# Causal rotary attention with residual, followed by a mixture-of-experts feed-forward layer

A Trainium2 kernel in raw Bass, and a series of changes to it. Each change is traced through the code, then its result is given.

Each engine has a `Queue` of instructions; a token that some later instruction needs adds one to that engine's semaphore, and `play` emits the waits before each instruction. `step` interleaves the stages for eight blocks of two 128-row tiles: norm, transpose, projection, rotary embedding and three-way bf16 splitting in front, two score passes with a row maximum between them, and the output projection, norms and routing behind. Some PSUM banks are handed out by `place` from a ring, with `readers` holding the evacuations that must finish before a bank is written again. Afterwards ten experts, two shared and eight routed, run in chunks of gate, up and down matmuls on float32 values split into two `F32R` parts, and `ACC` collects their weighted sum. Waits on tokens and on DMA semaphores are the only order between engines, and also the declared order between dependent instructions of one engine.

## The inputs

The reference program's inputs, by name, type and shape:

~~~text
L0_attn_x: float32 [8, 256, 256]
L0_attn_Wq: float32 [256, 256]
L0_attn_Wk: float32 [256, 64]
L0_attn_Wv: float32 [256, 64]
L0_attn_Wo: float32 [256, 256]
L0_attn_b_out: float32 [256]
L0_ffn_w_router: float32 [8, 256]
L0_ffn_wg: float32 [8, 640, 256]
L0_ffn_wu: float32 [8, 640, 256]
L0_ffn_wd: float32 [8, 256, 640]
L0_ffn_sg: float32 [2, 640, 256]
L0_ffn_su: float32 [2, 640, 256]
L0_ffn_sd: float32 [2, 256, 640]
~~~

## The kernel

This version passes the check below.

~~~python
from contextlib import ExitStack
import concourse.bass as bass
from concourse import mybir
F32 = mybir.dt.float32
F32R = mybir.dt.float32r
BF16 = mybir.dt.bfloat16
F16 = mybir.dt.float16
ALU = mybir.AluOpType
ACT = mybir.ActivationFunctionType
AXX = mybir.AxisListType.X
P = 128
NB = 8
NT = 16
NG = 8
NE = 8
NX = 10
IC = 5
TG = 4
EPS = 1e-5
LEAD = 7
TB = 4
SCALE = 8 ** -0.5
class Token:
    def __init__(self, sem, value=None):
        self.sem, self.value, self.wanted = sem, value, False
class Queue:
    def __init__(self, sem):
        self.sem, self.items = sem, []
    def __call__(self, after, what):
        token = Token(self.sem)
        for t in after:
            if t is not None:
                t.wanted = True
        self.items.append((after, what, token))
        return token
    def dma(self, after, out, in_, sem, count):
        for t in after:
            if t is not None:
                t.wanted = True
        self.items.append((after, lambda e: e.dma_start(out, in_).then_inc(sem, 16), None))
        return Token(sem, 16 * count)
    def count(self):
        n = 0
        for _, _, token in self.items:
            if token is not None and token.wanted:
                n += 1
                token.value = n
    def play(self, eng):
        seen = {}
        for after, what, token in self.items:
            need = {}
            for t in after:
                if t is not None:
                    need[t.sem] = max(need.get(t.sem, 0), t.value)
            for sem, value in need.items():
                if seen.get(sem, 0) < value:
                    eng.wait_ge(sem, value)
                    seen[sem] = value
            if what is None:
                continue
            ins = what(eng)
            if token is not None and token.wanted:
                ins.then_inc(self.sem, 1)
def build(nc, x, wqkv, wo, bout, wr, wffn, rope, cf32, cbf, out):
    ctx = ExitStack()
    with ctx:
        def sem(name):
            return ctx.enter_context(nc.semaphore(name))
        def sb(name, shape, dt, stack=ctx):
            return stack.enter_context(nc.sbuf_tensor(name, shape, dt))
        pe, act, dve, pool, sp = (Queue(sem(n)) for n in ("s_pe", "s_act", "s_dve", "s_pool", "s_sp"))
        PS = ctx.enter_context(nc.psum_tensor("PS", [P, 4096], F32))
        def bank(b, lo=0, hi=512):
            return PS[:, 512 * b + lo:512 * b + hi]
        X1 = sb("X1", [P, NT, 256], F32)
        XH = sb("XH", [P, 2, NT * P], F32R)
        XL = sb("XL", [P, 2, NT * P], F32R)
        RAW = sb("RAW", [P, 3840], F32)
        BN = sb("BN", [P, 48, 6], F32)
        MV = sb("MV", [P, 48, 2], F32)
        VE = sb("VE", [P, 48], F32)
        RS = sb("RS", [P, 48], F32)
        mhalf = sb("mhalf", [P, 1], F32)
        CF = sb("CF", [P, 192], F32)
        identf = CF[:, 0:128]
        LT = CF[:, 128:192]
        ES = sb("ES", [P, NT, NE], F32)
        CMB = sb("CMB", [P, NT, NE], F32)
        CTX = sb("CTX", [P, 2, 2, 256], F32)
        CTT = sb("CTT", [P, 2, 256], F32)
        YY = sb("YY", [P, 2, 256], F32)
        BO = sb("BO", [P, 256], F32)
        WO = sb("WO", [P, 2, 256], F32)
        WRF = sb("WRF", [P, 16], F32)
        WRH = sb("WRH", [P, 16], F32R)
        WRL = sb("WRL", [P, 16], F32R)
        att = ExitStack()
        def ab(name, shape, dt):
            return sb(name, shape, dt, att)
        QT = ab("QT", [P, 3, 16, 256], BF16)
        KAB = ab("KAB", [P, 3, NG, 2, 256], BF16)
        QC = ab("QC", [P, 2, 32, 64], BF16)
        KC = ab("KC", [P, 2, NG, 2, 64], BF16)
        VP = ab("VP", [P, 4, 2, NG, 25], BF16)
        NMT = ab("NMT", [48, 2, 256], BF16)
        NM = ab("NM", [P, 2, 2, 16], F32)
        NR = ab("NR", [P, 2, 16], F32)
        NBF = ab("NBF", [P, 2, 48], BF16)
        PF = ab("PF", [P, 2, 1536], F32)
        PH = ab("PH", [P, 3, 1536], F16)
        PL = ab("PL", [P, 3, 1536], F16)
        WQ = ab("WQ", [P, 2, 384], F32)
        CB = ab("CB", [P, 3 * 128], BF16)
        ident = CB[:, 0:128]
        maskn = CB[:, 128:256]
        maskt = CB[:, 256:384]
        ROPE = ab("ROPE", [P, 2, 16], F32)
        XN = ab("XN", [P, 2, 256], F32)
        XNT = ab("XNT", [P, 2, 256], F32)
        RQ = ab("RQ", [P, 2, 384], F32)
        RA = ab("RA", [P, 2, 320], F32)
        RB = ab("RB", [P, 2, 320], F32)
        RR = ab("RR", [P, 2, 320], F32)
        RT = ab("RT", [P, 2, 320], F32)
        VR = ab("VR", [P, 2, 64], F32)
        CS = ab("CS", [P, 128], F32)
        RC = ab("RC", [P, 16], F32)
        att.close()
        ACC = sb("ACC", [P, NT, 256], F32)
        WH = [sb(f"WH{n}", [P, 3840], F32R) for n in range(2)]
        WL = [sb(f"WL{n}", [P, 3840], F32R) for n in range(2)]
        SS = sb("SS", [P, 2, 512], F32)
        HF = sb("HF", [P, 2, 512], F32)
        HH = sb("HH", [P, 4, 512], F32R)
        HL = sb("HL", [P, 4, 512], F32R)
        RK = sb("RK", [P, 3, 1024], F32)
        SG = sb("SG", [P, 3, 128], F32)
        SM = sb("SM", [P, 2, 16], F32)
        def mm(after, o, l, r, start, stop=True):
            return pe(after, lambda e: e.matmul(o, l, r, start=start, stop=stop, skip_group_check=True))
        def tr(after, o, i, idn):
            return pe(after, lambda e: e.transpose(o, i, idn))
        def actv(after, o, i, func=ACT.Copy, scale=1.0):
            return act(after, lambda e: e.activation(o, i, func, scale=scale))
        def cp(after, o, i):
            return dve(after, lambda e: e.tensor_copy(o, i))
        def tt(after, o, a, b, op):
            return dve(after, lambda e: e.tensor_tensor(o, a, b, op))
        def ts(after, o, i, s1, s2, op0, op1):
            return dve(after, lambda e: e.tensor_scalar(o, i, s1, s2, op0, op1))
        def wide(mask, k):
            return mask.unsqueeze(1).broadcast_to([P, k, 128])
        st = {}
        d_x = [sp.dma([], X1[:, 2 * b:2 * b + 2, :],
                      x[256 * b:256 * b + 256, :].rearrange("(t p) d -> p t d", p=P), sem(f"d_x{b}"), 1)
               for b in range(1)]
        d_cf = act.dma([], CF[:, :], cf32, sem("d_cf"), 1)
        d_wq = act.dma([], WQ[:, :, :], wqkv.rearrange("(k p) n -> p k n", p=P), sem("d_wq"), 1)
        d_rp = sp.dma([], ROPE[:, :, :], rope, sem("d_rp"), 1)
        d_cb = sp.dma([], CB[:, :].bitcast(mybir.dt.uint16), cbf, sem("d_cb"), 1)
        d_x += [sp.dma([], X1[:, 2 * b:2 * b + 2, :],
                       x[256 * b:256 * b + 256, :].rearrange("(t p) d -> p t d", p=P), sem(f"d_x{b}"), 1)
                for b in range(1, NB)]
        d_wo = sp.dma([], WO[:, :, :], wo.rearrange("(k p) n -> p k n", p=P), sem("d_wo"), 1)
        d_bo = sp.dma([], BO[:, :], bout, sem("d_bo"), 1)
        d_wr = sp.dma([], WRF[:, :], wr, sem("d_wr"), 1)
        s_nm = [sem(f"d_nm{k}") for k in range(6)]
        s_raw = sem("d_raw")
        def load_expert(e, after):
            return sp.dma(after, RAW[:, :], wffn[e], s_raw, e + 1)
        raw = load_expert(0, [])
        z_mh = pool([], lambda e: e.memset(mhalf[:, :], -0.5))
        z_qc = pool([], lambda e: e.memset(QC[:, :, :, 48:64], 0.0))
        z_kc = pool([], lambda e: e.memset(KC[:, :, :, :, 48:64], 0.0))
        z_one = pool([z_kc], lambda e: e.memset(KC[:, :, :, :, 48:51], 1.0))
        z_vp = pool([], lambda e: e.memset(VP[:, :, :, :, 24:25], 1.0))
        def clear(u, after):
            z = KAB[:, u, :, :, :].bitcast(F32)
            a = pool([after], lambda e: e.memset(z[64:128, :, 0, :], 0.0))
            st["z", u] = st["z"] = pool([a], lambda e: e.memset(z[0:64, :, 1, :], 0.0))
        def stats(after, src, i):
            a = dve(after, lambda e: e.bn_stats(BN[:, i, :], src))
            b = dve([a], lambda e: e.bn_aggr(MV[:, i, :], BN[:, i, :]))
            c = ts([b], VE[:, i:i + 1], MV[:, i, 1:2], EPS, None, ALU.add, ALU.bypass)
            return pool([c, z_mh, st.get("z")], lambda e: e.tensor_tensor(RS[:, i:i + 1], VE[:, i:i + 1], mhalf[:, :], ALU.pow))
        def normed(after, o, src, i):
            return ts(after, o, src, MV[:, i, 0:1], RS[:, i:i + 1], ALU.subtract, ALU.mult)
        ring = [3, 4, 5, 7]
        readers = {b: [] for b in range(8)}
        turn = [0]
        def place():
            b = ring[turn[0] % len(ring)]
            turn[0] += 1
            return b
        def front_stats(i):
            st["xs", i] = stats([d_x[i // 2]], X1[:, i, :], i)
            if i in (1, 3, 5):
                clear(i // 2, st["xs", i])
        def front_norm(i):
            st["xn", i] = normed([st["xs", i], st.get(("xnr", i - 2))], XN[:, i % 2, :], X1[:, i, :], i)
        def front_turn(i):
            c = place()
            for k in range(2):
                t = tr([st["xn", i], d_cf] + readers[c], bank(c, 128 * k, 128 * k + 128),
                       XN[:, i % 2, 128 * k:128 * k + 128], identf)
            st["xnr", i] = t
            e = actv([t, st.get(("qkv", i - 2))], XNT[:, i % 2, :], bank(c, 0, 256))
            readers[c] = [e]
            st["xnt", i] = e
        def front_qkv(i):
            c = place()
            for k in range(2):
                t = mm([st["xnt", i], d_wq] + readers[c], bank(c, 0, 384), XNT[:, i % 2, 128 * k:128 * k + 128],
                       WQ[:, k, :], k == 0, k == 1)
            st["qkv", i] = t
            e = actv([t, st.get(("rqr", i - 2))], RQ[:, i % 2, :], bank(c, 0, 384))
            readers[c] = [e]
            st["rq", i] = e
        def parts_of(i):
            T = i % 2
            r = RQ[:, T, :]
            return (T, r, VP[:, (i // 2) % 4, T, :, :], r[:, 320:384].rearrange("p (h d) -> p h d", d=8),
                    VR[:, i % 2, :].rearrange("p (h d) -> p h d", d=8),
                    RR[:, i % 2, :].rearrange("p (h d) -> p h d", d=8), RT[:, i % 2, :].rearrange("p (h d) -> p h d", d=8),
                    QC[:, T, :, :].rearrange("p h (s d) -> p h s d", d=8),
                    KC[:, T, :, :, :].rearrange("p h u (s d) -> p h u s d", d=8)[:, :, 0, :, :])
        def front_rope(i):
            T, r, vb, v, vr, R, Rt, Q, K = parts_of(i)
            qk = r[:, 0:320].rearrange("p (h d) -> p h d", d=8)
            C = ROPE[:, T, 0:8].unsqueeze(1).broadcast_to([P, 40, 8])
            S = ROPE[:, T, 8:16].unsqueeze(1).broadcast_to([P, 40, 8])
            rb = RB[:, i % 2, :].rearrange("p (h d) -> p h d", d=8)
            a1 = tt([st["rq", i], d_rp], RA[:, i % 2, :].rearrange("p (h d) -> p h d", d=8), qk, C, ALU.mult)
            a2 = tt([], rb[:, :, 0:4], qk[:, :, 4:8], S[:, :, 0:4], ALU.mult)
            a3 = tt([], rb[:, :, 4:8], qk[:, :, 0:4], S[:, :, 4:8], ALU.mult)
            st["a3", i] = a3
            st["v1", i] = cp([st.get(("pv", i // 2 - 4)), z_vp], vb[:, :, 0:8], v)
        def front_first(i):
            T, r, vb, v, vr, R, Rt, Q, K = parts_of(i)
            a4 = tt([st["a3", i]], RR[:, i % 2, :], RA[:, i % 2, :], RB[:, i % 2, :], ALU.add)
            st["v2", i] = tt([st["v1", i]], vr, v, vb[:, :, 0:8], ALU.subtract)
            st["q1", i] = cp([a4, z_qc, z_one, st.get(("qtr", i - 2))], Q[:, :, 0:3, :],
                             R[:, 0:32, :].unsqueeze(2).broadcast_to([P, 32, 3, 8]))
        def front_second(i):
            T, r, vb, v, vr, R, Rt, Q, K = parts_of(i)
            cp([st.get(("ktr", i - 2))], K[:, :, 0:4:3, :], R[:, 32:40, :].unsqueeze(2).broadcast_to([P, 8, 2, 8]))
            k1 = cp([], K[:, :, 5, :], R[:, 32:40, :])
            v3 = cp([st["v2", i]], vb[:, :, 8:16], vr)
            st["q2", i] = tt([st["q1", i]], Rt[:, 0:32, :], R[:, 0:32, :], Q[:, :, 0, :], ALU.subtract)
            st["k2", i] = tt([k1], Rt[:, 32:40, :], R[:, 32:40, :], K[:, :, 0, :], ALU.subtract)
            v4 = tt([v3], vb[:, :, 16:24], vr, vb[:, :, 8:16], ALU.subtract)
            st["rqr", i] = v4
            st["v", i] = v4
        def front_third(i):
            T, r, vb, v, vr, R, Rt, Q, K = parts_of(i)
            q3 = cp([st["q2", i]], Q[:, :, 3:5, :], Rt[:, 0:32, :].unsqueeze(2).broadcast_to([P, 32, 2, 8]))
            k3 = cp([st["k2", i]], K[:, :, 1:5:3, :], Rt[:, 32:40, :].unsqueeze(2).broadcast_to([P, 8, 2, 8]))
            st["q4", i] = tt([q3], Q[:, :, 5, :], Rt[:, 0:32, :], Q[:, :, 3, :], ALU.subtract)
            k4 = tt([k3], K[:, :, 2, :], Rt[:, 32:40, :], K[:, :, 1, :], ALU.subtract)
            st["k5", i] = cp([k4], KC[:, T, :, 1, :], KC[:, T, :, 0, :])
        def spread_q(i, m):
            b, T = i // 2, i % 2
            c = place()
            o = bank(c).bitcast(BF16)
            for n in range(8):
                p = 8 * m + n
                t = tr([st["q4", i], d_cb] + readers[c], o[:, 128 * n:128 * n + 128],
                       QC[:, T, 2 * p:2 * p + 2, :].rearrange("p h d -> p (h d)"), ident)
            if m == 1:
                st["qtr", i] = t
            e = actv([t, st.get(("p2", 8 * (b - 2) - 1))], QT[:, b % 3, 8 * m:8 * m + 8, 128 * T:128 * T + 128],
                     o.rearrange("p (n t) -> p n t", t=128))
            readers[c] = [e]
            st["qt", i] = e
        def spread_k(i):
            b, T = i // 2, i % 2
            c = place()
            o = bank(c).bitcast(BF16)
            for n in range(NG):
                t = tr([st["k5", i], d_cb] + readers[c], o[:, 128 * n:128 * n + 128],
                       KC[:, T, n, :, :].rearrange("p u d -> p (u d)"), ident)
            st["ktr", i] = t
            kv = o.rearrange("p (n t) -> p n t", t=128)
            old = st.get(("p2", 8 * (b - 2) - 1))
            actv([t, old, st["z", b % 3]], KAB[0:64, b % 3, :, 0, 128 * T:128 * T + 128], kv[0:64])
            e = actv([], KAB[64:128, b % 3, :, 1, 128 * T:128 * T + 128], kv[64:128])
            readers[c] = [e]
            st["kt", i] = e
        def pass1(n):
            b, g = n // 8, n % 8
            u = b % 3
            h, q = n // 4 % 2, n % 4
            w = [st["qt", 2 * b + 1], st["kt", 2 * b + 1]]
            c = place()
            mm(w + readers[c], bank(c).rearrange("p (a t) -> p a t", a=4), ident, wide(maskn, 4), True, False)
            for j in range(2):
                t = mm([], bank(c, 256 * j, 256 * j + 256), QT[:, u, 2 * g + j, 0:128],
                       KAB[:, u, g, :, 0:128], False)
            readers[c] = [most([t, st.get(("nmr", n // 4 - 2))], NM[:, h, 0, 4 * q:4 * q + 4],
                               bank(c).rearrange("p (h t) -> p h t", t=128))]
            for j in range(2):
                c = place()
                o = bank(c).rearrange("p (a t) -> p a t", a=2)
                mm(readers[c], o[:, :, 128:256], ident, wide(maskn, 2), True, False)
                t = mm([], bank(c), QT[:, u, 2 * g + j, 128:256],
                       KAB[:, u, g, :, :].rearrange("p a t -> p (a t)"), False)
                r = most([t], NM[:, h, 1, 4 * q + 2 * j:4 * q + 2 * j + 2], o)
                readers[c] = [r]
            st["p1", n] = r
        def most(after, o, i):
            return dve(after, lambda e: e.tensor_reduce(o, i, AXX, ALU.max, negate=True))
        def neg_parts(m):
            src = NM[:, m % 2, :, :].rearrange("p t (i a) -> p t a i", a=2)
            nb = NBF[:, :, :].rearrange("p t (a s i) -> p t a s i", a=2, s=3)
            nr = NR[:, :, :].rearrange("p t (a i) -> p t a i", a=2)
            a = cp([st["p1", 4 * m + 3], st.get(("nbt", m - 1))], nb[:, :, :, 0, :], src)
            b = tt([a], nr, src, nb[:, :, :, 0, :], ALU.subtract)
            st["nmr", m] = b
            c = cp([b], nb[:, :, :, 1, :], nr)
            st["nb", m] = tt([c], nb[:, :, :, 2, :], nr, nb[:, :, :, 1, :], ALU.subtract)
        def neg_turn(m):
            c = place()
            o = bank(c, 0, 128).bitcast(BF16)
            for T in range(2):
                t = tr([st["nb", m]] + readers[c], o[0:48, 128 * T:128 * T + 128], NBF[:, T, :], ident)
            st["nbt", m] = t
            e = actv([t, st.get(("nmt", m - 2))], NMT[:, m % 2, :], o[0:48, :])
            readers[c] = [e]
            b, h = m // 2, m % 2
            for a in range(2):
                for s in range(3):
                    k = 3 * a + s
                    r = sp.dma([e, st.get(("p2", 4 * (m - 1)))],
                               QT[64 * a + 48 + s:64 * a + 49 + s, b % 3, 8 * h:8 * h + 8, :],
                               NMT[24 * a + 8 * s:24 * a + 8 * s + 8, m % 2, :], s_nm[k], m + 1)
                    st["row", m, k] = r
            st["nmt", m] = r
        def pass2(n):
            b, g = n // 8, n % 8
            u = b % 3
            w = readers[0] + [st["row", n // 4, k] for k in range(6)]
            for a in range(2):
                o = bank(a).rearrange("p (j t) -> p j t", j=2)
                mm(w, o[:, :, 0:128], ident, wide(maskt, 2), True, False)
                w = []
                mm([], o, KAB[:, u, g, a, 0:128], QT[:, u, 2 * g:2 * g + 2, :], False)
            o = bank(2).rearrange("p (a j t) -> p a j t", a=2, j=2)
            mm([], bank(2).rearrange("p (a t) -> p a t", a=4), ident, wide(maskt, 4), True, False)
            for a in range(2):
                t = mm([], o[:, a, :, :], KAB[:, u, g, a, 128:256], QT[:, u, 2 * g:2 * g + 2, 128:256], False)
            st["p2", n] = t
            pf, ph, pl = PF[:, n % 2, :], PH[:, n % 3, :], PL[:, n % 3, :]
            e = actv([t, st.get(("lo", n - 2)), st.get(("hi", n - 2))], pf, PS[:, 0:1536], ACT.Exp, SCALE)
            readers[0] = [e]
            st["e", n] = e
        def parts(n):
            pf, ph, pl = PF[:, n % 2, :], PH[:, n % 3, :], PL[:, n % 3, :]
            h = actv([st["e", n], st.get(("pvg", n - 3))], ph, pf)
            st["hi", n] = h
            st["lo", n] = pool([h], lambda e: e.tensor_tensor(pl, pf, ph, ALU.subtract))
        def weigh(n):
            b, g = n // 8, n % 8
            vp = VP[:, b % 4, :, g, :]
            w = [st["hi", n], st["lo", n], st["v", 2 * b], st["v", 2 * b + 1]]
            if g % 2 == 0:
                w.append(st.get(("flush", n - 1)))
            for h4 in range(4):
                j, a = h4 // 2, h4 % 2
                c = 512 * a + 256 * j
                d = 1024 + 256 * a + 128 * j
                for T in range(2):
                    o = bank(6, 200 * T + 100 * (g % 2) + 25 * h4, 200 * T + 100 * (g % 2) + 25 * h4 + 25)
                    blocks = [(c, 0)] if T == 0 else [(c + 128, 0), (d, 1)]
                    for m, (at, kb) in enumerate(blocks):
                        for part in (PH, PL):
                            t = mm(w, o, part[:, n % 3, at:at + 128], vp[:, kb, :],
                                   m == 0 and part is PH, m == len(blocks) - 1 and part is PL)
                            w = []
            st["pvg", n] = t
            if g == 7:
                st["pv", b] = t
            if g % 2 == 1:
                src = bank(6, 0, 400).rearrange("p (h k) -> p h k", k=25)
                cs = CS[:, :].rearrange("p (h d) -> p h d", d=8)
                r1 = dve([t, st.get(("flush", n - 2))],
                         lambda e: e.reciprocal(RC[:, :], src[:, :, 24]))
                r2 = dve([], lambda e: e.tensor_reduce(
                    cs, src[:, :, 0:24].rearrange("p h (s d) -> p h d s", d=8), AXX, ALU.add))
                q = g // 2
                r3 = tt([r2, st.get(("ctr", 2 * b - 3))],
                        CTX[:, b % 2, :, 64 * q:64 * q + 64].rearrange("p t (h d) -> p t h d", d=8),
                        CS[:, :].rearrange("p (t h d) -> p t h d", t=2, d=8),
                        RC[:, :].rearrange("p (t h) -> p t h", t=2).unsqueeze(3).broadcast_to([P, 2, 8, 8]),
                        ALU.mult)
                st["flush", n] = r3
        def back_turn(i):
            b, T = i // 2, i % 2
            c = place()
            for k in range(2):
                t = tr([st["flush", 8 * b + 7]] + readers[c], bank(c, 128 * k, 128 * k + 128),
                       CTX[:, b % 2, T, 128 * k:128 * k + 128], identf)
            st["ctr", i] = t
            e = actv([t, st.get(("wo", i - 2))], CTT[:, T, :], bank(c, 0, 256))
            readers[c] = [e]
            st["ctt", i] = e
        def back_out(i):
            T = i % 2
            c = place()
            for k in range(2):
                t = mm([st["ctt", i], d_wo] + readers[c], bank(c, 0, 256), CTT[:, T, 128 * k:128 * k + 128],
                       WO[:, k, :], k == 0, k == 1)
            st["wo", i] = t
            y = tt([t, d_bo, st.get(("x2t", i - 2))], YY[:, T, :], bank(c, 0, 256), BO[:, :], ALU.add)
            readers[c] = [y]
            st["ys", i] = stats([y], YY[:, T, :], 16 + i)
        def back_norm(i):
            T = i % 2
            n1 = normed([st["ys", i]], YY[:, T, :], YY[:, T, :], 16 + i)
            x1 = tt([n1], X1[:, i, :], X1[:, i, :], YY[:, T, :], ALU.add)
            st["x1", i] = x1
            st["x1s", i] = stats([x1], X1[:, i, :], 32 + i)
        def back_norm2(i):
            T = i % 2
            st["x2", i] = normed([st["x1s", i], st.get(("x2t", i - 2))], YY[:, T, :], X1[:, i, :], 32 + i)
        def back_turn2(i):
            T = i % 2
            c = place()
            for k in range(2):
                t = tr([st["x2", i]] + readers[c], bank(c, 128 * k, 128 * k + 128),
                       YY[:, T, 128 * k:128 * k + 128], identf)
            st["x2t", i] = t
            src = bank(c, 0, 256).rearrange("p (k t) -> p k t", k=2)
            h = actv([t], XH[:, :, 128 * i:128 * i + 128], src)
            l = tt([h], XL[:, :, 128 * i:128 * i + 128], src, XH[:, :, 128 * i:128 * i + 128].bitcast(F32),
                   ALU.subtract)
            readers[c] = [l]
            st["xl", i] = l
        def back_route(i):
            c = place()
            w = [st["xl", i], t_wrl] + readers[c]
            n = 0
            for k in range(2):
                for a, r in ((XH, WRH), (XH, WRL), (XL, WRH), (XL, WRL)):
                    t = mm(w if n == 0 else [], bank(c, 0, 8), a[:, k, 128 * i:128 * i + 128],
                           r[:, 8 * k:8 * k + 8], n == 0, n == 7)
                    n += 1
            e = actv([t], ES[:, i, :], bank(c, 0, 8), ACT.Exp, -1.0)
            readers[c] = [e]
            st["es", i] = e
        WD = {}
        def split_piece(e, m, after):
            c = slice(768 * m, 768 * m + 768)
            hi, lo = WH[e % 2], WL[e % 2]
            h = actv([raw] + after, hi[:, c], RAW[:, c])
            l = tt([h], lo[:, c], RAW[:, c], hi[:, c].bitcast(F32), ALU.subtract)
            WD[e, m] = l
            return l
        def spread_q0(i):
            spread_q(i, 0)
        def spread_q1(i):
            spread_q(i, 1)
        FRONT = [(front_stats, -25), (front_norm, -24), (front_turn, -22), (front_qkv, -21), (front_rope, -20), (front_first, -19), (front_second, -18), (front_third, -17), (spread_q0, -14), (spread_q1, -13), (spread_k, -12)]
        BACK = [(back_turn, 11), (back_out, 12), (back_norm, 14), (back_norm2, 15), (back_turn2, 17), (back_route, 18)]
        START = -8
        SECOND = -8 + 1
        def step(n):
            if 0 <= n < 64:
                pass2(n)
            if 0 <= n + LEAD < 64:
                pass1(n + LEAD)
            if 0 <= n - 2 < 64:
                weigh(n - 2)
            if 0 <= n < 64:
                parts(n)
            if 0 <= n + LEAD < 64 and (n + LEAD) % 4 == 3:
                neg_parts((n + LEAD) // 4)
            if (n + LEAD - 1) % 4 == 3 and 0 <= n + LEAD - 1 < 64:
                neg_turn((n + LEAD - 1) // 4)
            for b in range(NB):
                for stages, lag in ((FRONT, 4), (BACK, TB)):
                    for what, at in stages:
                        for T in range(2):
                            if n == max(8 * b + at + lag * T, START if b == 0 else SECOND):
                                what(2 * b + T)
        for n in range(START, 66):
            step(n)
            if n == 0:
                t_wrh = cp([d_wr], WRH[:, :], WRF[:, :])
                t_wrl = tt([t_wrh], WRL[:, :], WRF[:, :], WRH[:, :].bitcast(F32), ALU.subtract)
        over = [st["pvg", 63], st["hi", 63], st["lo", 63], st["flush", 63], st["es", NT - 5]]
        ring[:] = [6, 7]
        readers[6] = [st["flush", 63]]
        def routing():
            over = [st["es", i] for i in range(NT)]
            es = ES[:, :, :].rearrange("p t e -> p (t e)")
            sg = SG[:, 0, :]
            a = ts(over, SG[:, 1, :], es, 1.0, None, ALU.add, ALU.bypass)
            b = dve([a], lambda e: e.reciprocal(sg, SG[:, 1, :]))
            f = sg.rearrange("p (t e) -> p t e", e=8).unsqueeze(2).broadcast_to([P, NT, 8, 8])
            m = sg.unsqueeze(2).broadcast_to([P, 128, 8])
            g = RK[:, 0, :]
            q = RK[:, 1, :]
            v4 = "p (t e f) -> p t e f"
            c = tt([b], g.rearrange(v4, t=NT, e=8), f, m.rearrange("p (t e) f -> p t e f", e=8), ALU.is_gt)
            d = tt([], q.rearrange(v4, t=NT, e=8), f, m.rearrange("p (t e) f -> p t e f", e=8), ALU.is_equal)
            k = tt([d], RK[:, 2, :].rearrange("p (t k) -> p t k", t=NT), q.rearrange("p (t k) -> p t k", t=NT),
                   LT.unsqueeze(1).broadcast_to([P, NT, 64]), ALU.mult)
            h = tt([k], q, g, RK[:, 2, :], ALU.add)
            r = dve([h], lambda e: e.tensor_reduce(SG[:, 1, :], q.rearrange("p (n f) -> p n f", f=8), AXX, ALU.add))
            s = ts([r], SG[:, 2, :], SG[:, 1, :], 1.5, None, ALU.is_lt, ALU.bypass)
            w = tt([s], SG[:, 1, :], sg, SG[:, 2, :], ALU.mult)
            u = dve([w], lambda e: e.tensor_reduce(SM[:, 0, :], SG[:, 1, :].rearrange("p (t e) -> p t e", e=8),
                                                   AXX, ALU.add))
            z = dve([u], lambda e: e.reciprocal(SM[:, 1, :], SM[:, 0, :]))
            return tt([z], CMB[:, :, :], SG[:, 1, :].rearrange("p (t e) -> p t e", e=8),
                      SM[:, 1, :].unsqueeze(2).broadcast_to([P, NT, 8]), ALU.mult)
        NC = NX * TG * IC
        gu = [readers[0], readers[0] + readers[3]]
        dn = [readers[4], readers[5]]
        fs = {}
        comb = None
        s_out = sem("d_out")
        d_out = None
        def chunk_up(n):
            e, tg, ic = n // (TG * IC), n // IC % TG, n % IC
            r = n % 2
            hi, lo = WH[e % 2], WL[e % 2]
            w = gu[r] + [st["xl", 4 * tg + q] for q in range(4)]
            w += [WD[e, ic]]
            for m in range(2):
                o = bank(2 * r + m)
                k6 = 0
                for k in range(2):
                    at = 768 * ic + 256 * m + 128 * k
                    xh = XH[:, k, 512 * tg:512 * tg + 512]
                    xl = XL[:, k, 512 * tg:512 * tg + 512]
                    for l, x_ in ((hi, xh), (hi, xl), (lo, xh)):
                        t = mm(w, o, l[:, at:at + 128], x_, k6 == 0, k6 == 5)
                        w = []
                        k6 += 1
                fs["g" if m == 0 else "u", n] = t
            s = actv([fs["g", n], fs.get(("h", n - 2))] + (over if n == 0 else []), SS[:, n % 2, :], bank(2 * r), ACT.Silu)
            h = tt([s, fs["u", n], fs.get(("hh", n - 2)), fs.get(("hl", n - 2))], HF[:, n % 2, :], SS[:, n % 2, :],
                   bank(2 * r + 1), ALU.mult)
            gu[r] = [s, h]
            fs["h", n] = h
            q = actv([h, fs.get(("d", n - 4))], HH[:, n % 4, :], HF[:, n % 2, :])
            fs["hh", n] = q
            fs["hl", n] = tt([q], HL[:, n % 4, :], HF[:, n % 2, :], HH[:, n % 4, :].bitcast(F32), ALU.subtract)
        def chunk_down(n):
            e, tg, ic = n // (TG * IC), n // IC % TG, n % IC
            hi, lo = WH[e % 2], WL[e % 2]
            at = 768 * ic + 512
            w = [fs["hh", n], fs["hl", n]]
            if ic == 0:
                w += dn[0] + dn[1]
            for q in range(4):
                o = bank(4 + q // 2, 256 * (q % 2), 256 * (q % 2) + 256)
                for m, (l, r_) in enumerate(((HH, hi), (HH, lo), (HL, hi))):
                    t = mm(w, o, l[:, n % 4, 128 * q:128 * q + 128], r_[:, at:at + 256],
                           ic == 0 and q % 2 == 0 and m == 0, ic == IC - 1 and m == 2)
                    w = []
            fs["d", n] = t
            if ic < IC - 1:
                return None
            for q in range(4):
                i = 4 * tg + q
                o = bank(4 + q // 2, 256 * (q % 2), 256 * (q % 2) + 256)
                acc = ACC[:, i, :]
                prev = fs.get(("acc", i))
                if e == 0:
                    a = cp([t], acc, o)
                elif e == 1:
                    a = tt([t, prev], acc, o, acc, ALU.add)
                else:
                    a = stt([t, prev, comb], acc, o, CMB[:, i, e - 2:e - 1], acc)
                fs["acc", i] = a
                dn[q // 2] = [a]
            if e == NX - 1:
                for q in range(4):
                    i = 4 * tg + q
                    fs["fs", i] = stats([fs["acc", i]], ACC[:, i, :], i)
                return tg
            return None
        def stt(after, o, i, s, a):
            return dve(after, lambda e: e.scalar_tensor_tensor(out=o, in0=i, scalar=s, in1=a,
                                                               op0=ALU.mult, op1=ALU.add))
        ends = []
        def finish(tg):
            for q in range(4):
                i = 4 * tg + q
                n1 = normed([fs["fs", i]], ACC[:, i, :], ACC[:, i, :], i)
                y = tt([n1], X1[:, i, :], X1[:, i, :], ACC[:, i, :], ALU.add)
                ends.append(sp.dma([y], out[128 * i:128 * i + 128, :], X1[:, i, :], s_out, len(ends) + 1))
        first = [split_piece(0, m, over) for m in range(5)]
        raw = load_expert(1, [first[-1]])
        for n in range(NC + 2):
            if 66 + n < 90:
                step(66 + n)
            if n < NC:
                chunk_up(n)
            if n == 24:
                comb = routing()
            if n >= 2:
                tg = chunk_down(n - 2)
                if tg is not None:
                    finish(tg)
            e, r = n // (TG * IC), n % (TG * IC)
            if r >= 3 and (r - 3) % 3 == 0 and (r - 3) // 3 < 5 and e + 1 < NX:
                m = (r - 3) // 3
                after = [fs["d", TG * IC * e - 1]] if e >= 1 else over
                last = split_piece(e + 1, m, after)
                if m == 4 and e + 2 < NX:
                    raw = load_expert(e + 2, [last])
        sp([ends[-1]], None)
        for q in (pe, act, dve, pool, sp):
            q.count()
        block = ctx.enter_context(nc.Block())
        @block.sync
        def _(eng):
            sp.play(eng)
        @block.gpsimd
        def _(eng):
            pool.play(eng)
        @block.scalar
        def _(eng):
            act.play(eng)
        @block.vector
        def _(eng):
            dve.play(eng)
        @block.tensor
        def _(eng):
            pe.play(eng)
def _constants():
    import numpy as np
    inv = np.float32(1.0) / np.float32([1.0, 10.0, 100.0, 1000.0])
    ang = (np.arange(256, dtype=np.float32)[:, None] * inv[None, :]).astype(np.float32).astype(np.float64)
    c, s = np.cos(ang), np.sin(ang)
    rope = np.concatenate([c, c, -s, s], 1).astype(np.float32)
    rope = np.ascontiguousarray(rope.reshape(2, 128, 16).transpose(1, 0, 2))
    cf = np.zeros((128, 192), np.float32)
    cf[:, :128] = np.eye(128)
    cf[:, 128:] = np.tril(np.ones((8, 8)), -1).reshape(1, 64)
    big = -1e30
    mn = np.triu(np.full((128, 128), big), 1)
    mt = np.tril(np.full((128, 128), big), -1)
    cb = np.concatenate([np.eye(128), mn, mt], 1)
    return rope, cf, (cb.astype(np.float32).view(np.uint32) >> 16).astype(np.uint16)
def kernel(L0_attn_x, L0_attn_Wq, L0_attn_Wk, L0_attn_Wv, L0_attn_Wo, L0_attn_b_out, L0_ffn_w_router,
           L0_ffn_wg, L0_ffn_wu, L0_ffn_wd, L0_ffn_sg, L0_ffn_su, L0_ffn_sd):
    import numpy as np
    import concourse.bacc as bacc
    from concourse.bass_utils import run_bass_kernel_spmd
    rope, cf, cb = _constants()
    g = np.concatenate([np.asarray(L0_ffn_sg), np.asarray(L0_ffn_wg)], 0)
    u = np.concatenate([np.asarray(L0_ffn_su), np.asarray(L0_ffn_wu)], 0)
    d = np.concatenate([np.asarray(L0_ffn_sd), np.asarray(L0_ffn_wd)], 0)
    w1 = np.stack([g, u], 1).reshape(10, 2, 5, 128, 2, 128).transpose(0, 5, 2, 1, 4, 3)
    w2 = d.reshape(10, 256, 5, 128).transpose(0, 3, 2, 1)
    wffn = np.concatenate([w1.reshape(10, 128, 5, 512), w2], 3).reshape(10, 128, 3840)
    data = {
        "x": np.asarray(L0_attn_x).reshape(2048, 256),
        "wqkv": np.concatenate([np.asarray(L0_attn_Wq), np.asarray(L0_attn_Wk), np.asarray(L0_attn_Wv)], 1),
        "wo": np.asarray(L0_attn_Wo),
        "bout": np.broadcast_to(np.asarray(L0_attn_b_out)[None, :], (128, 256)),
        "wr": np.asarray(L0_ffn_w_router).T.reshape(2, 128, 8).transpose(1, 0, 2).reshape(128, 16),
        "wffn": wffn,
        "rope": rope,
        "cf32": cf,
        "cbf": cb,
    }
    nc = bacc.Bacc("TRN2", target_bir_lowering=False, num_devices=1)
    arrays, args = {}, []
    for name, a in data.items():
        a = np.ascontiguousarray(a)
        arrays["in_" + name] = a
        args.append(nc.dram_tensor("in_" + name, a.shape, mybir.dt.from_np(a.dtype), kind="ExternalInput").ap())
    args.append(nc.dram_tensor("out_0", (2048, 256), F32, kind="ExternalOutput").ap())
    build(nc, *args)
    r = run_bass_kernel_spmd(nc, [arrays], core_ids=[0])
    return r.results[0]["out_0"].reshape(8, 256, 256)
~~~

## The check

Each version is built for the chip and then run in the instruction-level simulator with its race detector on. The run must end, and the outputs must be finite and agree with the reference within bounds. A version can fail by a data race (a PSUM bank conflict among them), a semaphore race, a deadlock, NaN or inf, wrong values, a read of memory that it has not written, or a refusal by the build. The simulator fills memory that was never written with NaN and refuses most reads of bytes that still belong to an earlier tile.

## Change 1, to the kernel above

~~~diff
--- before.py
+++ after.py
@@ -118,11 +118,11 @@
         XN = ab("XN", [P, 2, 256], F32)
         XNT = ab("XNT", [P, 2, 256], F32)
         RQ = ab("RQ", [P, 2, 384], F32)
-        RA = ab("RA", [P, 2, 320], F32)
-        RB = ab("RB", [P, 2, 320], F32)
-        RR = ab("RR", [P, 2, 320], F32)
-        RT = ab("RT", [P, 2, 320], F32)
-        VR = ab("VR", [P, 2, 64], F32)
+        RA = ab("RA", [P, 320], F32)
+        RB = ab("RB", [P, 320], F32)
+        RR = ab("RR", [P, 320], F32)
+        RT = ab("RT", [P, 320], F32)
+        VR = ab("VR", [P, 64], F32)
         CS = ab("CS", [P, 128], F32)
         RC = ab("RC", [P, 16], F32)
         att.close()
@@ -150,12 +150,11 @@
             return dve(after, lambda e: e.tensor_scalar(o, i, s1, s2, op0, op1))
         def wide(mask, k):
             return mask.unsqueeze(1).broadcast_to([P, k, 128])
-        st = {}
         d_x = [sp.dma([], X1[:, 2 * b:2 * b + 2, :],
                       x[256 * b:256 * b + 256, :].rearrange("(t p) d -> p t d", p=P), sem(f"d_x{b}"), 1)
                for b in range(1)]
-        d_cf = act.dma([], CF[:, :], cf32, sem("d_cf"), 1)
-        d_wq = act.dma([], WQ[:, :, :], wqkv.rearrange("(k p) n -> p k n", p=P), sem("d_wq"), 1)
+        d_cf = sp.dma([], CF[:, :], cf32, sem("d_cf"), 1)
+        d_wq = sp.dma([], WQ[:, :, :], wqkv.rearrange("(k p) n -> p k n", p=P), sem("d_wq"), 1)
         d_rp = sp.dma([], ROPE[:, :, :], rope, sem("d_rp"), 1)
         d_cb = sp.dma([], CB[:, :].bitcast(mybir.dt.uint16), cbf, sem("d_cb"), 1)
         d_x += [sp.dma([], X1[:, 2 * b:2 * b + 2, :],
@@ -170,19 +169,18 @@
             return sp.dma(after, RAW[:, :], wffn[e], s_raw, e + 1)
         raw = load_expert(0, [])
         z_mh = pool([], lambda e: e.memset(mhalf[:, :], -0.5))
-        z_qc = pool([], lambda e: e.memset(QC[:, :, :, 48:64], 0.0))
-        z_kc = pool([], lambda e: e.memset(KC[:, :, :, :, 48:64], 0.0))
+        z_qc = pool([], lambda e: e.memset(QC[:, :, :, :], 0.0))
+        z_kc = pool([], lambda e: e.memset(KC[:, :, :, :, :], 0.0))
+        z_kab = pool([], lambda e: e.memset(KAB[:, :, :, :, :], 0.0))
         z_one = pool([z_kc], lambda e: e.memset(KC[:, :, :, :, 48:51], 1.0))
-        z_vp = pool([], lambda e: e.memset(VP[:, :, :, :, 24:25], 1.0))
-        def clear(u, after):
-            z = KAB[:, u, :, :, :].bitcast(F32)
-            a = pool([after], lambda e: e.memset(z[64:128, :, 0, :], 0.0))
-            st["z", u] = st["z"] = pool([a], lambda e: e.memset(z[0:64, :, 1, :], 0.0))
+        z_vp = pool([], lambda e: e.memset(VP[:, :, :, :, :], 1.0))
+        t_wrh = cp([d_wr], WRH[:, :], WRF[:, :])
+        t_wrl = tt([t_wrh], WRL[:, :], WRF[:, :], WRH[:, :].bitcast(F32), ALU.subtract)
         def stats(after, src, i):
             a = dve(after, lambda e: e.bn_stats(BN[:, i, :], src))
             b = dve([a], lambda e: e.bn_aggr(MV[:, i, :], BN[:, i, :]))
             c = ts([b], VE[:, i:i + 1], MV[:, i, 1:2], EPS, None, ALU.add, ALU.bypass)
-            return pool([c, z_mh, st.get("z")], lambda e: e.tensor_tensor(RS[:, i:i + 1], VE[:, i:i + 1], mhalf[:, :], ALU.pow))
+            return pool([c, z_mh], lambda e: e.tensor_tensor(RS[:, i:i + 1], VE[:, i:i + 1], mhalf[:, :], ALU.pow))
         def normed(after, o, src, i):
             return ts(after, o, src, MV[:, i, 0:1], RS[:, i:i + 1], ALU.subtract, ALU.mult)
         ring = [3, 4, 5, 7]
@@ -192,10 +190,9 @@
             b = ring[turn[0] % len(ring)]
             turn[0] += 1
             return b
+        st = {}
         def front_stats(i):
             st["xs", i] = stats([d_x[i // 2]], X1[:, i, :], i)
-            if i in (1, 3, 5):
-                clear(i // 2, st["xs", i])
         def front_norm(i):
             st["xn", i] = normed([st["xs", i], st.get(("xnr", i - 2))], XN[:, i % 2, :], X1[:, i, :], i)
         def front_turn(i):
@@ -220,8 +217,8 @@
             T = i % 2
             r = RQ[:, T, :]
             return (T, r, VP[:, (i // 2) % 4, T, :, :], r[:, 320:384].rearrange("p (h d) -> p h d", d=8),
-                    VR[:, i % 2, :].rearrange("p (h d) -> p h d", d=8),
-                    RR[:, i % 2, :].rearrange("p (h d) -> p h d", d=8), RT[:, i % 2, :].rearrange("p (h d) -> p h d", d=8),
+                    VR[:, :].rearrange("p (h d) -> p h d", d=8),
+                    RR[:, :].rearrange("p (h d) -> p h d", d=8), RT[:, :].rearrange("p (h d) -> p h d", d=8),
                     QC[:, T, :, :].rearrange("p h (s d) -> p h s d", d=8),
                     KC[:, T, :, :, :].rearrange("p h u (s d) -> p h u s d", d=8)[:, :, 0, :, :])
         def front_rope(i):
@@ -229,15 +226,15 @@
             qk = r[:, 0:320].rearrange("p (h d) -> p h d", d=8)
             C = ROPE[:, T, 0:8].unsqueeze(1).broadcast_to([P, 40, 8])
             S = ROPE[:, T, 8:16].unsqueeze(1).broadcast_to([P, 40, 8])
-            rb = RB[:, i % 2, :].rearrange("p (h d) -> p h d", d=8)
-            a1 = tt([st["rq", i], d_rp], RA[:, i % 2, :].rearrange("p (h d) -> p h d", d=8), qk, C, ALU.mult)
+            rb = RB[:, :].rearrange("p (h d) -> p h d", d=8)
+            a1 = tt([st["rq", i], d_rp], RA[:, :].rearrange("p (h d) -> p h d", d=8), qk, C, ALU.mult)
             a2 = tt([], rb[:, :, 0:4], qk[:, :, 4:8], S[:, :, 0:4], ALU.mult)
             a3 = tt([], rb[:, :, 4:8], qk[:, :, 0:4], S[:, :, 4:8], ALU.mult)
             st["a3", i] = a3
             st["v1", i] = cp([st.get(("pv", i // 2 - 4)), z_vp], vb[:, :, 0:8], v)
         def front_first(i):
             T, r, vb, v, vr, R, Rt, Q, K = parts_of(i)
-            a4 = tt([st["a3", i]], RR[:, i % 2, :], RA[:, i % 2, :], RB[:, i % 2, :], ALU.add)
+            a4 = tt([st["a3", i]], RR[:, :], RA[:, :], RB[:, :], ALU.add)
             st["v2", i] = tt([st["v1", i]], vr, v, vb[:, :, 0:8], ALU.subtract)
             st["q1", i] = cp([a4, z_qc, z_one, st.get(("qtr", i - 2))], Q[:, :, 0:3, :],
                              R[:, 0:32, :].unsqueeze(2).broadcast_to([P, 32, 3, 8]))
@@ -282,7 +279,7 @@
             st["ktr", i] = t
             kv = o.rearrange("p (n t) -> p n t", t=128)
             old = st.get(("p2", 8 * (b - 2) - 1))
-            actv([t, old, st["z", b % 3]], KAB[0:64, b % 3, :, 0, 128 * T:128 * T + 128], kv[0:64])
+            actv([t, old, z_kab], KAB[0:64, b % 3, :, 0, 128 * T:128 * T + 128], kv[0:64])
             e = actv([], KAB[64:128, b % 3, :, 1, 128 * T:128 * T + 128], kv[64:128])
             readers[c] = [e]
             st["kt", i] = e
~~~

Rotary scratch buffers become single, whole-buffer memsets replace the partial clears, input loads move to the `sp` queue, and the `WRH`/`WRL` split is also issued early. Two things are to be checked: whether `RA` and `RB` hold tile `i` until `front_first(i)` reads them, and whether every write into `QC`, `KC`, `KAB` and `VP` follows the memset that covers it.

The early `t_wrh` and `t_wrl` are the first two vector instructions; six statistics instructions and two norms follow. At `START` block 0 then issues `front_rope(0)`, `front_rope(1)` and only afterwards `front_first(0)`, because the loop over `T` is the inner one. `a1` of tile 0 is the eleventh vector instruction. `a1` of tile 1 writes the same single `RA` four places later, and its wait on `st["rq", 1]` reaches back only to the norm of tile 1, the tenth. The two writes of `RA` have no order between them, a data race, and `a4` of tile 0 would read tile 1's products. `RR`, `RT` and `VR` are overwritten early in the same way, later in the queue.

For the memsets, `q1` waits on `z_qc` and `z_one`, and `z_one` waits on `z_kc`; the copies into `K` follow `q1` on the vector queue. `v1` waits on `z_vp`, and the first `actv` of `spread_k` waits on `z_kab`. Those writes are ordered, so the version breaks on `RA`.

Verdict: it fails with a data race.

Result: the version failed with a data race.

~~~text
RaceCondition: Single-core race (core 0)
WRITE(RA) without proper synchronization with prior op WRITE(RA) which is DVE instruction #11, but this WRITE is only synchronized with DVE instructions through #10.
Prior Instruction I-2050 : DVE TensorTensor wait:S[d_rp]>=16 out=[dt.float32@RA_set:[[320, 128], [1, 320]]] in=[dt.float32@RQ_set:[[768, 128], [1, 320]], dt.float32@ROPE_set:[[32, 128], [0, 40], [1, 8]]] op=AluOpType.mult 
Current Instruction I-2055 : DVE TensorTensor wait:S[s_act]>=4 out=[dt.float32@RA_set:[[320, 128], [1, 320]]] in=[dt.float32@RQ_set+384:[[768, 128], [1, 320]], dt.float32@ROPE_set+16:[[32, 128], [0, 40], [1, 8]]] op=AluOpType.mult 
~~~

## Change 2, to the kernel above

~~~diff
--- before.py
+++ after.py
@@ -182,7 +182,7 @@
             a = dve(after, lambda e: e.bn_stats(BN[:, i, :], src))
             b = dve([a], lambda e: e.bn_aggr(MV[:, i, :], BN[:, i, :]))
             c = ts([b], VE[:, i:i + 1], MV[:, i, 1:2], EPS, None, ALU.add, ALU.bypass)
-            return pool([c, z_mh, st.get("z")], lambda e: e.tensor_tensor(RS[:, i:i + 1], VE[:, i:i + 1], mhalf[:, :], ALU.pow))
+            return pool([c, z_mh], lambda e: e.tensor_tensor(RS[:, i:i + 1], VE[:, i:i + 1], mhalf[:, :], ALU.pow))
         def normed(after, o, src, i):
             return ts(after, o, src, MV[:, i, 0:1], RS[:, i:i + 1], ALU.subtract, ALU.mult)
         ring = [3, 4, 5, 7]
~~~

The `pow` instruction in `stats` no longer waits for the latest `KAB` clear recorded in `st["z"]`. Two things are to be checked: whether `s_pool` reaches each counted value only after the clear or `pow` it stands for has finished, and whether the `pow`, through `RS`, `VE` and `mhalf`, needs nothing that `clear` writes.

On `s_pool` the five first memsets are values 1 to 5, the `pow` of tiles 0 and 1 are 6 and 7, the memsets of `clear(0)` 8 and 9, and the `pow` of tile 2 is 10. Both clear tokens stay wanted, by the partner memset and by `spread_k`. The memset at partition 64 waits for 7, and its partner for 8, so only the partner, on partitions 0 to 63, can overlap tile 2's `pow`. Both start at partition 0, so a core serves the same partitions in each. The Trainium skill, "GPSIMD Engine Reference", says a core starts an instruction after finishing its share of the one before, and completion needs all eight cores. Value 9 therefore follows the memset and 10 the `pow`.

The `pow` reads `VE[:, i:i + 1]` and `mhalf`, and writes `RS[:, i:i + 1]`. It still waits on `c` and `z_mh`, which produce its inputs, and `KAB` is none of these. Readers of `KAB` go through `st["z", b % 3]` in `spread_k` and `st["kt", 2 * b + 1]` in `pass1`, so the zeros are in place.

Verdict: it passes the check.

Result: the version passed the check.

## Change 3, on top of change 2

~~~diff
--- before.py
+++ after.py
@@ -118,11 +118,11 @@
         XN = ab("XN", [P, 2, 256], F32)
         XNT = ab("XNT", [P, 2, 256], F32)
         RQ = ab("RQ", [P, 2, 384], F32)
-        RA = ab("RA", [P, 2, 320], F32)
-        RB = ab("RB", [P, 2, 320], F32)
-        RR = ab("RR", [P, 2, 320], F32)
-        RT = ab("RT", [P, 2, 320], F32)
-        VR = ab("VR", [P, 2, 64], F32)
+        RA = ab("RA", [P, 320], F32)
+        RB = ab("RB", [P, 320], F32)
+        RR = ab("RR", [P, 320], F32)
+        RT = ab("RT", [P, 320], F32)
+        VR = ab("VR", [P, 64], F32)
         CS = ab("CS", [P, 128], F32)
         RC = ab("RC", [P, 16], F32)
         att.close()
@@ -174,10 +174,12 @@
         z_kc = pool([], lambda e: e.memset(KC[:, :, :, :, 48:64], 0.0))
         z_one = pool([z_kc], lambda e: e.memset(KC[:, :, :, :, 48:51], 1.0))
         z_vp = pool([], lambda e: e.memset(VP[:, :, :, :, 24:25], 1.0))
-        def clear(u, after):
+        def clear(u):
             z = KAB[:, u, :, :, :].bitcast(F32)
-            a = pool([after], lambda e: e.memset(z[64:128, :, 0, :], 0.0))
-            st["z", u] = st["z"] = pool([a], lambda e: e.memset(z[0:64, :, 1, :], 0.0))
+            pool([], lambda e: e.memset(z[64:128, :, 0, :], 0.0))
+            st["z", u] = pool([], lambda e: e.memset(z[0:64, :, 1, :], 0.0))
+        t_wrh = cp([d_wr], WRH[:, :], WRF[:, :])
+        t_wrl = tt([t_wrh], WRL[:, :], WRF[:, :], WRH[:, :].bitcast(F32), ALU.subtract)
         def stats(after, src, i):
             a = dve(after, lambda e: e.bn_stats(BN[:, i, :], src))
             b = dve([a], lambda e: e.bn_aggr(MV[:, i, :], BN[:, i, :]))
@@ -195,7 +197,7 @@
         def front_stats(i):
             st["xs", i] = stats([d_x[i // 2]], X1[:, i, :], i)
             if i in (1, 3, 5):
-                clear(i // 2, st["xs", i])
+                clear(i // 2)
         def front_norm(i):
             st["xn", i] = normed([st["xs", i], st.get(("xnr", i - 2))], XN[:, i % 2, :], X1[:, i, :], i)
         def front_turn(i):
@@ -220,8 +222,8 @@
             T = i % 2
             r = RQ[:, T, :]
             return (T, r, VP[:, (i // 2) % 4, T, :, :], r[:, 320:384].rearrange("p (h d) -> p h d", d=8),
-                    VR[:, i % 2, :].rearrange("p (h d) -> p h d", d=8),
-                    RR[:, i % 2, :].rearrange("p (h d) -> p h d", d=8), RT[:, i % 2, :].rearrange("p (h d) -> p h d", d=8),
+                    VR[:, :].rearrange("p (h d) -> p h d", d=8),
+                    RR[:, :].rearrange("p (h d) -> p h d", d=8), RT[:, :].rearrange("p (h d) -> p h d", d=8),
                     QC[:, T, :, :].rearrange("p h (s d) -> p h s d", d=8),
                     KC[:, T, :, :, :].rearrange("p h u (s d) -> p h u s d", d=8)[:, :, 0, :, :])
         def front_rope(i):
@@ -229,15 +231,15 @@
             qk = r[:, 0:320].rearrange("p (h d) -> p h d", d=8)
             C = ROPE[:, T, 0:8].unsqueeze(1).broadcast_to([P, 40, 8])
             S = ROPE[:, T, 8:16].unsqueeze(1).broadcast_to([P, 40, 8])
-            rb = RB[:, i % 2, :].rearrange("p (h d) -> p h d", d=8)
-            a1 = tt([st["rq", i], d_rp], RA[:, i % 2, :].rearrange("p (h d) -> p h d", d=8), qk, C, ALU.mult)
+            rb = RB[:, :].rearrange("p (h d) -> p h d", d=8)
+            a1 = tt([st["rq", i], d_rp], RA[:, :].rearrange("p (h d) -> p h d", d=8), qk, C, ALU.mult)
             a2 = tt([], rb[:, :, 0:4], qk[:, :, 4:8], S[:, :, 0:4], ALU.mult)
             a3 = tt([], rb[:, :, 4:8], qk[:, :, 0:4], S[:, :, 4:8], ALU.mult)
             st["a3", i] = a3
             st["v1", i] = cp([st.get(("pv", i // 2 - 4)), z_vp], vb[:, :, 0:8], v)
         def front_first(i):
             T, r, vb, v, vr, R, Rt, Q, K = parts_of(i)
-            a4 = tt([st["a3", i]], RR[:, i % 2, :], RA[:, i % 2, :], RB[:, i % 2, :], ALU.add)
+            a4 = tt([st["a3", i]], RR[:, :], RA[:, :], RB[:, :], ALU.add)
             st["v2", i] = tt([st["v1", i]], vr, v, vb[:, :, 0:8], ALU.subtract)
             st["q1", i] = cp([a4, z_qc, z_one, st.get(("qtr", i - 2))], Q[:, :, 0:3, :],
                              R[:, 0:32, :].unsqueeze(2).broadcast_to([P, 32, 3, 8]))
~~~

Rotary scratch buffers become single, `clear` drops its waits and its `st["z"]` entry, and the `WRH`/`WRL` split is also issued early. Two things are to be checked: whether `RA` and `RB` hold tile `i` until `front_first(i)` reads them, and whether waiting on `st["z", b % 3]` alone orders both memsets of `KAB` before its readers.

Block 0 issues `front_rope(0)`, `front_rope(1)`, then `front_first(0)`. `a1` of tile 1 waits only on `d_rp` and `st["rq", 1]`, so it overwrites the single `RA` before `a4` of tile 0 reads it. That is a fault.

The two memsets of `clear` are adjacent, and only the second is counted. Each core takes instructions in order and completion needs all eight cores, so that count covers both. `spread_k` waits on it, which orders the readers.

What decides is how `clear(0)` begins. It follows tile 1's `pow` on the Pool queue, and its first memset has no wait. The `pow` spans 128 partitions, so partitions 64 to 127 fall to cores 4 to 7. The memset starts at partition 64 and is dealt out from core 0, to cores 0 to 3. By the Trainium skill, "GPSIMD Engine Reference", consecutive Pool instructions are no barrier between cores, so two cores can write the same partitions at once, which the race detector refuses even though `RS` and `KAB` are different buffers. This comes before the fault on `RA`, since tile 1's norm, and so its `a1`, waits for that `pow` to complete.

Verdict: it fails with a data race.

Result: the version failed with a data race.

~~~text
RaceCondition: Serialization hazard (Pool instruction with Q7 core 4 writing SBUF partitions 64-79 then Pool instruction with Q7 core 0 writing SBUF partitions 64-79): the earlier instruction is Pool instruction #12 and engine Pool is only synchronized with Pool instructions through #7 when the current instruction issues; two Q7 cores both reading, or both writing, the same 16 SBUF partitions at the same time can corrupt data and hang the Pool engine (seen on trn2 hardware). Make the Pool engine wait for the earlier instruction's completion before it issues the current one.
Earlier instruction:
I-255 :  PL TensorTensor wait:S[s_dve]>=7 out=[dt.float32@RS_set+1:[[48, 128], [1, 1]]] in=[dt.float32@VE_set+1:[[48, 128], [1, 1]], dt.float32@mhalf_set:[[1, 128], [1, 1]]] op=AluOpType.pow  update:S[s_pool]++1
Current instruction:
[cut]
~~~
